# A change to a kernel

A Trainium2 kernel in raw Bass. Each change is traced through the code before it is run; then its result is given, and at the end why.

## The inputs

From the reference program:

~~~python
kernel_name = 'mk_decoder_preln_d1_seqx_r8_e365d6'
~~~

The reference program's inputs, by name, type and shape:

~~~text
x: float32 [8, 128, 512]
ctx_4096: float32 [8, 128, 512]
L0_attn_Wq: float32 [512, 512]
L0_attn_Wk: float32 [128, 512]
L0_attn_Wv: float32 [128, 512]
L0_attn_Wo: float32 [512, 512]
L0_xattn_Wq: float32 [512, 4096]
L0_xattn_Wk: float32 [512, 512]
L0_xattn_Wv: float32 [512, 512]
L0_xattn_Wo: float32 [4096, 512]
L0_ffn_gate_w: float32 [512, 8]
L0_ffn_up_w: float32 [512, 1024]
L0_ffn_down_w: float32 [1024, 512]
L0_ffn_fc1_w: float32 [512, 256]
L0_ffn_fc2_w: float32 [256, 512]
L0_ffn_expert_w: float32 [256, 256]
L0_ffn_ln_gamma: float32 [512]
L0_ffn_ln_beta: float32 [512]
~~~

## The kernel

This version passes the check below. Parts that the changes do not touch are left out, as marked.

~~~python
from contextlib import ExitStack
import numpy as np
import concourse.bass as bass
from concourse import mybir
F32 = mybir.dt.float32
F32R = mybir.dt.float32r
ALU = mybir.AluOpType
ACT = mybir.ActivationFunctionType
AX = mybir.AxisListType
P = 128
NB = 8
D = 512
KC = D // P
EPS = 1e-5
SH, SKV, SD = 32, 8, 16
SG = SH // SKV
S_SCALE = 1.0 / float(np.sqrt(SD))
MASKED = -float(2.0 ** 126)
XH, XKV, XD = 32, 4, 128
XG = XH // XKV
# ... lines 21 to 27 left out
def decoder_layer(nc, x, ctx, s_wq, s_wk, s_wv, s_wo, x_wq, x_wk, x_wv, x_wo, gate_w, up_w, down_w,
                  fc1_w, fc2_w, expert_w, gamma, beta, rope, out):
    with ExitStack() as stack:
# ... lines 31 to 33 left out
        for region, size in (("X", 16 * KB), ("XT", 32 * KB), ("WQ", 32 * KB), ("WO", 32 * KB),
# ... lines 35 to 38 left out
        def sb(name, region, kb, shape, dt=F32):
            return nc.alloc_sbuf_tensor_at(name, [P, *shape], dt, offset=at[region] + int(kb * KB))
# ... lines 41 to 45 left out
        rope_t = sb("rope_t", "C", 1, [4 * SD])
# ... lines 47 to 51 left out
        bd_mask = sb("bd_mask", "C", 1.53125, [SG])
        bd_half = sb("bd_half", "C", 1.9375, [2, SG])
# ... lines 54 to 59 left out
        XTh = sb("XTh", "XT", 0, [KC, NB * P], F32R)
        XTl = sb("XTl", "XT", 16, [KC, NB * P], F32R)
        SQh = sb("SQh", "WO", 0, [KC, D], F32R)
        SQl = sb("SQl", "WO", 8, [KC, D], F32R)
        SOh = sb("SOh", "WO", 16, [SG, D], F32R)
        SOl = sb("SOl", "WO", 24, [SG, D], F32R)
# ... lines 66 to 69 left out
        SKVh = sb("SKVh", "KV", 0, [KC, 2 * P], F32R)
        SKVl = sb("SKVl", "KV", 4, [KC, 2 * P], F32R)
# ... lines 72 to 94 left out
        VBW = P + SD
        Vbdh = sb("Vbdh", "F", 0, [SKV * VBW], F32R)
        Vbdl = sb("Vbdl", "F", 4.5, [SKV * VBW], F32R)
        OTh, OTl = PTah[:, 0, :], PTal[:, 0, :]
        rope_q1 = sb("rope_q1", "WQ", 12, [KC, P])
        rope_q2 = sb("rope_q2", "WQ", 14, [KC, P])
        q_rot = sb("q_rot", "WQ", 28, [KC, P])
        rope_k1 = sb("rope_k1", "WQ", 30, [P])
# ... lines 103 to 109 stand in the diff
        WQh = sb("WQh", "WQ", 0, [XG, KC, P], F32R)
        WQl = sb("WQl", "WQ", 16, [XG, KC, P], F32R)
        WOh = sb("WOh", "WO", 0, [XG, D], F32R)
        WOl = sb("WOl", "WO", 16, [XG, D], F32R)
        Qh = sb("Qh", "Q", 0, [2, XG, KEYS], F32R)
        Ql = sb("Ql", "Q", 16, [2, XG, KEYS], F32R)
        Oh = sb("Oh", "O", 0, [2, XG, P], F32R)
        Ol = sb("Ol", "O", 8, [2, XG, P], F32R)
        KV = sb("KV", "KV", 0, [3, 1024], F32R)
# ... lines 119 to 129 left out
        DNh = sb("DNh", "XT", 0, [IC, D], F32R)
        DNl = sb("DNl", "XT", 16, [IC, D], F32R)
# ... lines 132 to 159 left out
        kv_scratch = nc.dram_tensor("kv_scratch", (XKV, NB, P, 1024), F32, kind="Internal").ap()
        bank = [stack.enter_context(nc.psum_tensor(f"bank{i}", [P, 512], F32)) for i in range(8)]
        def split3(pe, dst, lh, ll, rh, rl, start, stop):
            pe.matmul(dst, lh, rh, start=start, stop=False)
            pe.matmul(dst, lh, rl, start=False, stop=False)
            return pe.matmul(dst, ll, rh, start=False, stop=stop)
        ld_x0, ld_x, ld_q, ld_kv, ld_o, ld_xk, ld_xv, ld_rope = (sem(n) for n in (
            "ld_x0", "ld_x", "ld_q", "ld_kv", "ld_o", "ld_xk", "ld_xv", "ld_rope"))
        ld_cx = [sem(f"ld_cx{i}") for i in range(4)]
        st_u = [sem(f"st_u{i}") for i in range(SLOTS)]
        g_const, g_rstd1, g_rstd, g_kbd, g_norm, g_xk, g_xv = (sem(n) for n in (
            "g_const", "g_rstd1", "g_rstd", "g_kbd", "g_norm", "g_xk", "g_xv"))
        pe_w, pe_xn, pe_ct, pe_ht, pe_qkv, pe_u, pe_qk, pe_s, pe_pt, pe_pv, pe_wo = (sem(n) for n in (
            "pe_w", "pe_xn", "pe_ct", "pe_ht", "pe_qkv", "pe_u", "pe_qk", "pe_s", "pe_pt", "pe_pv", "pe_wo"))
        a_w, a_xn, a_ct, a_ht, a_v, a_u, a_qk, a_exp, a_pt, a_o = (sem(n) for n in (
            "a_w", "a_xn", "a_ct", "a_ht", "a_v", "a_u", "a_qk", "a_exp", "a_pt", "a_o"))
        a_wog, a_xk, a_xv = sem("a_wog"), sem("a_xk"), sem("a_xv")
        v_ptl_half, v_ol_half = sem("v_ptl_half"), sem("v_ol_half")
        v_c, v_w, v_st, v_xn, v_xnl, v_ctl, v_htl, v_rt, v_qr, v_vl, v_ul, v_qkl, v_kbd, v_nb, \
            v_rec, v_ptl, v_ol, v_x2, v_st2, v_xn2 = (sem(n) for n in (
                "v_c", "v_w", "v_st", "v_xn", "v_xnl", "v_ctl", "v_htl", "v_rt", "v_qr", "v_vl", "v_ul",
# ... lines 181 to 226 left out
        def raw_view(slot, dst):
            v = raw[:, slot, :]
            if len(dst.shape) == 3:
                v = v.rearrange("p (k n) -> p k n", k=dst.shape[1])
            return v
        def targets(kind, i):
            if kind == "wo":
                return WOh[:, i, :], WOl[:, i, :]
# ... lines 235 to 255 stand in the diff
            return 1 + max(n for n, (kind, i, _, part, _) in enumerate(UNITS)
                           if part == 0 and i == (b if kind == "v" else b // 4))
        block = stack.enter_context(nc.Block())
# ... lines 259 to 268 stand in the diff
            sp.dma_start(rawO[:], s_wo.rearrange("(m p) n -> p m n", p=P)).then_inc(ld_o, 16)
            sp.dma_start(rawXV[:], x_wv.rearrange("(k p) n -> p k n", p=P)).then_inc(ld_xv, 16)
            sp.dma_start(x_res[:, 1:, :], x[1:].rearrange("b t d -> t b d")).then_inc(ld_x, 16)
            for b in range(4, NB):
                sp.wait_ge(pe_ct, b - 3)
                sp.dma_start(cx[:, b - 4, :], ctx[b]).then_inc(ld_cx[b - 4], 16)
            def store_unit(n):
                kind, i, g, part, _ = UNITS[n]
                slot = n % SLOTS
                sp.wait_ge(v_ul, n + 1)
                for hl in range(2):
                    src = f32(KVst[:, slot, hl, :])
                    if kind == "k":
                        at_k = hl * KEYS + part * P
                        sp.dma_start(kv_scratch[g, 4 * i:4 * i + 4, :, at_k:at_k + P].rearrange("b p n -> p b n"),
                                     src.rearrange("p (b n) -> p b n", n=P)).then_inc(st_u[slot], 16)
                    else:
                        at_v = (2 + hl) * KEYS + part * P
                        sp.dma_start(kv_scratch[:, i, :, at_v:at_v + P].rearrange("g p n -> p g n"),
                                     src.rearrange("p (g n) -> p g n", n=P)).then_inc(st_u[slot], 16)
            def stored(count):
                for slot in range(SLOTS):
                    sp.wait_ge(st_u[slot], stored_in(slot, count))
            for n in range(U_L0 - 3):
                store_unit(n)
# ... lines 294 to 309 stand in the diff
                store_unit(n)
            def first_loads(g):
                for n in range(4):
                    src = wo_src(g, n)
                    sp.wait_ge(b_g_w, W0 + WPG * g + n - 3)
                    sp.dma_start(raw[:, n, :], src).then_inc(b_ld[n], 16)
            first_loads(0)
            for n in range(U_E0 + 2, NU):
                store_unit(n)
            stored(NU)
            def group(g, last):
# ... lines 321 to 324 left out
                for k in range(DUOS):
                    for n, (step, kind, i) in enumerate(w_loads):
                        if step == k and n >= 4:
                            sp.wait_ge(b_g_w, W0 + WPG * g + n - 3)
                            dst = targets(kind, i)[0]
                            src = (wo_src(g, i) if kind == "wo" else wq_src(g + 1, i) if kind == "wq"
                                   else ffn_chunks[i][0])
                            sp.dma_start(raw_view(n % 4, dst), src).then_inc(b_ld[n % 4], 16)
                    if k == 26 and not last:
                        first_loads(g + 1)
                    for done, gg, b in kv_loads:
                        if done == k + 1:
                            sp.wait_ge(b_pe_pv, DUOS * g + done)
                            sp.dma_start(f32(KV[:, b % 3, :]), kv_scratch[gg, b]).then_inc(b_kv[b % 3], 16)
            for g in range(XKV):
                group(g, g == XKV - 1)
            sp.wait_ge(b_pe_wo, PB * NB * XKV + 1)
            sp.dma_start(gam[:], gamma.partition_broadcast(P)).then_inc(c_ld, 16)
            sp.dma_start(bet[:], beta.partition_broadcast(P)).then_inc(c_ld, 16)
            sp.sem_inc(c_out[0], 16)
            sp.sem_inc(c_out[1], 16)
            with sp.Fori(0, NB // 2) as c:
                for t in range(2):
                    tile = sp.snap(2 * c + t)
                    sp.wait_ge(c_v_n, 6 * c + 3 * t + 9)
                    sp.dma_start(out[tile], yo[:, t, :]).then_inc(c_out[t], 16)
            sp.wait_ge(c_out[0], 16 * (NB // 2) + 16)
            sp.wait_ge(c_out[1], 16 * (NB // 2) + 16)
        @block.gpsimd
        def _(gp):
# ... lines 355 to 368 left out
            gp.affine_select(out=bd_half[:], in_=bd_half[:], compare_op=ALU.is_ge, fill=0.0, base=0,
                             pattern=[[-64, 2], [-SD, SG]], channel_multiplier=1).then_inc(g_const, 1)
            gp.wait_ge(g_const, 7)
            gp.affine_select(out=bd_half[:], in_=bd_half[:], compare_op=ALU.is_ge, fill=0.0, base=SD - 1,
                             pattern=[[64, 2], [SD, SG]], channel_multiplier=-1).then_inc(g_const, 1)
            gp.wait_ge(g_const, 8)
            gp.tensor_tensor(bd_mask[:], bd_half[:, 0, :], bd_half[:, 1, :], ALU.add).then_inc(g_const, 1)
            def diagonal_keys(b, ms):
                for m in ms:
                    gp.wait_ge(a_qk, 2 * b + 2)
                    src = f32(KTh[:, m, :]).unsqueeze(1).to_broadcast([P, SG, P])
                    gp.tensor_tensor(Kbdh[:, m, :].rearrange("p (c k) -> p c k", c=SG), src,
                                     bd_mask[:].unsqueeze(2).to_broadcast([P, SG, P]), ALU.mult).then_inc(g_kbd, 1)
            def lo_part(src, count, dst, hi):
                gp.wait_ge(b_a_w, count)
                gp.tensor_tensor(dst, src, f32(hi), ALU.subtract).then_inc(b_g_w, 1)
            def first_wq_lo(h):
                lo_part(raw_first[:, h, :].rearrange("p (k n) -> p k n", k=KC), h + 1, WQl[:, h, :, :], WQh[:, h, :, :])
            def normalise(b, j):
                gp.wait_ge(v_rec, SKV * b + j + 1)
                pj = Pa[:, j % PS, :].rearrange("p (c k) -> p c k", c=SG)
                gp.tensor_tensor(pj, pj, a_rec[:, SG * j:SG * j + SG].unsqueeze(2).to_broadcast([P, SG, P]),
                                 ALU.mult).then_inc(g_norm, 1)
            def batch(b, last):
                for j in range(2, SKV):
# ... lines 394 to 407 left out
            for kc in range(KC):
                gp.wait_ge(a_xk, kc + 1)
                gp.tensor_tensor(XKl[:, kc, :], rawXK[:, kc, :], f32(XKh[:, kc, :]), ALU.subtract).then_inc(g_xk, 1)
            gp.wait_ge(g_const, 9)
            diagonal_keys(0, range(KC))
            for kc in range(KC):
                gp.wait_ge(a_xv, kc + 1)
                gp.tensor_tensor(XVl[:, kc, :], rawXV[:, kc, :], f32(XVh[:, kc, :]), ALU.subtract).then_inc(g_xv, 1)
# ... lines 416 to 432 left out
            def group(g, last):
                chunks = chunk_steps(last)
                def split_weights(k):
                    for n, (step, kind, i) in enumerate(chunks):
                        if step == k:
                            hi, lo = targets(kind, i)
                            lo_part(raw_view(n % 4, lo), W0 + WPG * g + n + 1, lo, hi)
                for k in range(DUOS):
                    if k + 2 < DUOS:
                        norm(g, k + 2)
                    elif not last:
# ... lines 444 to 446 left out
                    split_weights(k)
                split_weights(DUOS)
            for g in range(XKV):
                group(g, g == XKV - 1)
# ... lines 451 to 453 left out
                    gp.wait_ge(c_v_n, 6 * c + 6)
                    gp.tensor_tensor(xb[:, t, :], x_res[:, 2 * c + t, :], bet[:], ALU.add).then_inc(c_g_xb, 1)
                for t in range(2 if last else 4):
                    inv_std(4 * c + t + 3)
            with gp.Fori(0, NB // 2 - 1) as c:
                pair(c, False)
            pair(NB // 2 - 1, True)
        @block.tensor
# ... lines 462 to 474 stand in the diff
                pe.wait_ge(v_xn, b + 1)
                for kc in range(KC):
                    op = pe.transpose(bank[0][:, kc * P:(kc + 1) * P], xn[:, kc * P:(kc + 1) * P], ident[:])
                op.then_inc(pe_xn, 1)
            def q_product(kcs):
                for kc in kcs:
                    op = split3(pe, bank[1][:], xnTh[:, kc, :], xnTl[:, kc, :], SQh[:, kc, :], SQl[:, kc, :],
                                kc == 0, kc == KC - 1)
                if KC - 1 in kcs:
                    op.then_inc(pe_qkv, 1)
            def kv_product(kcs):
                for kc in kcs:
                    op = split3(pe, bank[0][:, 0:2 * P], xnTh[:, kc, :], xnTl[:, kc, :], SKVh[:, kc, :],
                                SKVl[:, kc, :], kc == 0, kc == KC - 1)
                if KC - 1 in kcs:
                    op.then_inc(pe_qkv, 1)
            def turn_qk(b):
                pe.wait_ge(v_qr, 2 * b + 2)
                for m in range(KC):
                    op = pe.transpose(bank[1][:, m * P:(m + 1) * P], q_rot[:, m, :], ident[:])
                op.then_inc(pe_qk, 1)
                for m in range(KC):
                    op = pe.transpose(bank[4][:, m * P:(m + 1) * P], kr[:, m * P:(m + 1) * P], ident[:])
                op.then_inc(pe_qk, 1)
            def turn_context(b):
                pe.wait_ge(ld_cx[b % 4], 16 * (b // 4) + 16)
                for kc in range(KC):
                    op = pe.transpose(bank[CBANK[b]][:, kc * P:(kc + 1) * P], cx[:, b % 4, kc * P:(kc + 1) * P], ident[:])
                op.then_inc(pe_ct, 1)
            def turn_latents(b):
                pe.wait_ge(v_xn2, b + 1)
# ... lines 506 to 517 stand in the diff
                                    XTh[:, kc, cols], XTl[:, kc, cols], kc == 0, kc == KC - 1)
                    else:
# ... lines 520 to 526 stand in the diff
                    pe.wait_ge(a_exp, SKV * b + 2 * m - 1)
                for bk, _ in halves:
                    pe.matmul(bk[:].rearrange("p (c k) -> p c k", c=SG), ident_r[:],
                              mask_r[:].unsqueeze(1).to_broadcast([P, SG, P]), start=True, stop=False)
                pe.wait_ge(g_kbd, KC * b + m + 1)
                for bk, rows in halves:
                    pe.matmul(bk[:], QTh[rows, m, :], Kbdh[rows, m, :], start=False, stop=False)
                pe.wait_ge(v_qkl, 2 * b + 1)
                for bk, rows in halves:
                    pe.matmul(bk[:], QTl[rows, m, :], Kbdh[rows, m, :], start=False, stop=False)
                pe.wait_ge(v_kbd, KC * b + m + 1)
                for bk, rows in halves:
                    pe.matmul(bk[:], QTh[rows, m, :], Kbdl[rows, m, :], start=False, stop=True).then_inc(pe_s, 1)
# ... lines 540 to 544 left out
                                XTh[:, kc, pair * KEYS:(pair + 1) * KEYS], XTl[:, kc, pair * KEYS:(pair + 1) * KEYS],
                                kc == 0, kc == KC - 1)
                op.then_inc(b_pe_q, 1)
            def first_queries(heads):
                for h in heads:
                    queries(h + 1, h, 0, QBANK[h // 2])
            def batch(b, last):
                def turn(j):
# ... lines 553 to 559 stand in the diff
                                          Pa[:, j % PS, c * P:(c + 1) * P], ident[:])
                    op.then_inc(pe_pt, 1)
                def values(j):
                    if j == SKV - 1:
                        for n, split in enumerate((v_ptl_half, v_ptl)):
                            pe.wait_ge(split, SKV * b + SKV if n else b + 1)
                            cols = slice(n * KEYS, (n + 1) * KEYS)
# ... lines 567 to 570 left out
                    pe.wait_ge(v_ptl, SKV * b + j + 1)
                    if j == 0:
                        pe.wait_ge(v_vl, b + 1)
                        pe.wait_ge(v_ul, U_B0 + 2 * b)
                    op = split3(pe, bank[7][:], Vbdh[:, j * P:(j + 1) * P], Vbdl[:, j * P:(j + 1) * P],
                                PTah[:, j % 2, :], PTal[:, j % 2, :], j == 0, False)
                for j in range(SKV):
# ... lines 578 to 584 stand in the diff
                            if b:
                                pe.wait_ge(v_htl, b)
                            else:
                                pe.wait_ge(v_ctl, 6)
                            turn_xn(b + 1)
                        scores(b, 2)
                    if j == 2 and not last:
                        pe.wait_ge(v_xnl, b + 2)
                        pe.wait_ge(v_ul, U_B0 + 2 * b + 1)
                        q_product((0, 1))
                    if j == 3:
                        scores(b, 3)
                        if not last:
                            q_product((2, 3))
                    if j == 4 and not last:
                        kv_product(range(KC))
# ... lines 601 to 607 stand in the diff
                        values(j - 1)
                values(SKV - 1)
                if not last:
# ... lines 611 to 617 stand in the diff
                    op = split3(pe, bank[6][:], OTh[:, g * P:(g + 1) * P], OTl[:, g * P:(g + 1) * P], SOh[:, g, :],
                                SOl[:, g, :], g == 0, g == SG - 1)
                op.then_inc(pe_wo, 1)
                if not last:
                    scores(b + 1, 1)
                unit(U_E0 - 1 if last else U_B0 + 2 * b + 1)
                if not last:
# ... lines 625 to 676 stand in the diff
                b, i = k // PB, k % PB
                slot = b % 3
                if i == 0:
                    pe.wait_ge(b_kv[slot], 16 * ((3 if slot < 2 else 2) * g + b // 3 + 1))
                if b % 2 == 0:
                    pe.wait_ge(b_v_q, 4 + 16 * g + 4 * (b // 2) - 4 + i + 1)
                for h in range(2):
# ... lines 684 to 709 left out
            unit(U_E0)
            unit(U_E0 + 1)
            pe.wait_ge(v_x2, NB)
            unit(U_E0 + 2)
            unit(U_E0 + 3)
            unit(U_E0 + 4)
# ... lines 716 to 718 left out
            pe.wait_ge(v_ul, U_E0 + 1)
# ... lines 720 to 730 left out
            def group(g, last):
                for k in range(DUOS):
                    if k + 2 < DUOS or not last:
                        if k + 2 < DUOS:
                            if k:
                                pe.wait_ge(b_a_exp, DUOS * g + k)
                            elif g:
# ... lines 738 to 751 left out
                    if k < DUOS - XG or not last:
                        if k % 2 == 0:
                            pe.wait_ge(b_v_q, 4 + 16 * g + k // 2)
                        if g == 0 and k == 0:
                            pe.wait_ge(v_ul, NU)
# ... lines 757 to 768 left out
            for g in range(XKV):
                group(g, g == XKV - 1)
            pe.wait_ge(b_g_w, W0 + WPG * (XKV - 1) + XG + NUP + NFC)
            pe.wait_ge(c_v_g0, 3)
            def pair(c, last):
# ... lines 774 to 785 left out
                for n in range(IC // 2):
# ... lines 787 to 799 left out
                    if n == 1:
                        pe.wait_ge(b_g_w, W0 + WPG * (XKV - 1) + XG + NUP + NFC + 1)
# ... lines 802 to 818 left out
                pe.wait_ge(b_g_w, W0 + WPG * (XKV - 1) + XG + NF)
                pe.wait_ge(b_v_x, NB * XKV + 1)
# ... lines 821 to 826 left out
                    op.then_inc(c_pe_y, 1)
            with pe.Fori(0, NB // 2 - 1) as c:
                pair(c, False)
            pair(NB // 2 - 1, True)
        @block.scalar
        def _(act):
            def hi(dst, src):
# ... lines 834 to 843 stand in the diff
            def xn_hi(b):
                act.wait_ge(pe_xn, b + 1)
                hi(xnTh[:], bank[0][:].rearrange("p (k n) -> p k n", k=KC)).then_inc(a_xn, 1)
            def values_hi(b):
                act.wait_ge(pe_qkv, 2 * b + 2)
                hi(Vbdh[:].rearrange("p (j c) -> p j c", c=VBW)[:, :, 0:SD],
                   bank[0][:, P:2 * P].rearrange("p (j d) -> p j d", j=SKV)).then_inc(a_v, 1)
            def qk_hi(b):
                act.wait_ge(pe_qk, 2 * b + 1)
                hi(QTh[:], bank[1][:].rearrange("p (k n) -> p k n", k=KC)).then_inc(a_qk, 1)
                act.wait_ge(pe_qk, 2 * b + 2)
                hi(KTh[:], bank[4][:].rearrange("p (k n) -> p k n", k=KC)).then_inc(a_qk, 1)
            def context_hi(b):
                act.wait_ge(pe_ct, b + 1)
                hi(XTh[:, :, b * P:(b + 1) * P],
                   bank[CBANK[b]][:].rearrange("p (k n) -> p k n", k=KC)).then_inc(a_ct, 1)
            def latents_hi(b):
                act.wait_ge(pe_ht, b + 1)
                act.wait_ge(pe_u, ctx_units(b))
                hi(XTh[:, :, b * P:(b + 1) * P], bank[0][:].rearrange("p (k n) -> p k n", k=KC)).then_inc(a_ht, 1)
            def unit_hi(n):
                act.wait_ge(pe_u, n + 1)
                if n >= SLOTS:
                    act.wait_ge(st_u[n % SLOTS], 32 * (n // SLOTS))
                hi(KVst[:, n % SLOTS, 0, :], bank[UNITS[n][4]][:]).then_inc(a_u, 1)
            def probs(b, j):
                act.wait_ge(v_nb, SKV * b + j + 1)
                if SKV * b + j >= PS:
                    act.wait_ge(pe_pt, SKV * b + j - PS + 1)
                for c in range(SG):
                    h = SG * j + c
                    op = act.activation(Pa[:, j % PS, c * P:(c + 1) * P], bank[2 + j % 3][:, c * P:(c + 1) * P],
                                        ACT.Exp, bias=a_nb[:, h:h + 1], scale=1.0, accum_out=a_sum[:, h:h + 1])
                op.then_inc(a_exp, 1)
            def first_wq(h):
                act.wait_ge(b_ld_first, 16 * XG)
                act.wait_ge(pe_s, SKV * NB)
                hi(WQh[:, h, :, :], raw_first[:, h, :].rearrange("p (k n) -> p k n", k=KC)).then_inc(b_a_w, 1)
            def batch(b, last):
                for j in range(SKV):
                    act.wait_ge(pe_pt, SKV * b + j + 1)
                    hi(PTah[:, j % 2, :], bank[5 + j % 2][:]).then_inc(a_pt, 1)
                    if j + 3 < SKV:
                        probs(b, j + 3)
                    if j == 0:
                        unit_hi(U_B0 + 2 * b)
                        if not last:
                            xn_hi(b + 1)
                    if j in LAST_STEPS and last:
                        unit_hi(LAST_STEPS[j])
                if not last:
                    qk_hi(b + 1)
                act.wait_ge(pe_pv, b + 1)
                hi(OTh, bank[7][:]).then_inc(a_o, 1)
                if not last:
                    values_hi(b + 1)
                    for j in range(3):
                        probs(b + 1, j)
# ... lines 902 to 914 stand in the diff
            act.wait_ge(ld_xk, 16)
# ... lines 916 to 946 stand in the diff
                act.wait_ge(b_ld[slot], 16 * loads)
                hi(hi_dst, raw_view(slot, hi_dst)).then_inc(b_a_w, 1)
            def probs_b(g, k):
                act.wait_ge(b_v_nb, DUOS * g + k + 1)
                for h in range(2):
                    op = act.activation(Pb[:, k % 4, h, :], bank[k % 3][:, h * KEYS:(h + 1) * KEYS], ACT.Exp,
                                        bias=b_nb[:, k % 4, h:h + 1], scale=X_SCALE,
# ... lines 954 to 959 left out
            for n in range(4):
                first_wq(4 + n)
                unit_hi(U_E0 + n)
            unit_hi(U_E0 + 4)
            act.wait_ge(pe_u, NU)
# ... lines 965 to 982 left out
            def group(g, last):
                chunks = chunk_steps(last)
                def split_weights(k):
                    for n, (step, kind, i) in enumerate(chunks):
                        if step == k:
                            if kind == "wo":
                                act.wait_ge(b_pe_wo, PB * NB * g + 1)
                            elif kind == "wq" or i < NUP:
                                act.wait_ge(b_pe_q, XG + DUOS * g + 17 + i)
                            elif i < NUP + NFC:
                                act.wait_ge(b_pe_s, DUOS * g + 24)
                            elif i == NUP + NFC:
                                act.wait_ge(b_pe_pv, DUOS * g + 24)
                            else:
                                act.wait_ge(b_pe_q, XG + DUOS * g + 24)
                            weight(n % 4, 4 * g + n // 4 + 1, targets(kind, i)[0])
                for k in range(DUOS):
                    act.wait_ge(b_pe_pt, DUOS * g + k + 1)
                    hi(PTh[:, k % 2, :], bank[3 + k % 2][:]).then_inc(b_a_pt, 1)
                    if k + 2 < DUOS:
# ... lines 1003 to 1011 stand in the diff
                split_weights(DUOS)
            for g in range(XKV):
                group(g, g == XKV - 1)
            def x3_hi(c):
                for t in range(2):
                    act.wait_ge(c_pe_x, 2 * c + t + 1)
                    hi(X3h[:, :, t * P:(t + 1) * P],
# ... lines 1019 to 1039 left out
        def _(dve):
            def lo(dst, src, hi_part):
                return dve.tensor_tensor(dst, src, f32(hi_part), ALU.subtract)
            dve.memset(f32(Vbdh[:]), 0.0).then_inc(v_c, 1)
            dve.memset(f32(Vbdl[:]), 0.0).then_inc(v_c, 1)
            dve.wait_ge(g_const, 6)
            dve.tensor_copy(ident_r[:], ident[:]).then_inc(v_c, 1)
            dve.tensor_copy(mask_r[:], mask_f[:]).then_inc(v_c, 1)
            def ln1_stats(b):
                dve.drain()
                dve.bn_stats(stats1[:], x_res[:, b, :])
                dve.drain()
                dve.bn_aggr(mv1[:], stats1[:])
                dve.drain()
# ... lines 1054 to 1064 stand in the diff
            def norm_stats(src, sem_st):
                dve.drain()
                dve.bn_stats(stats[:], src)
                dve.drain()
                dve.bn_aggr(mv[:], stats[:])
                dve.drain()
                dve.tensor_scalar(var_eps[:], mv[:, 1:2], EPS, None, ALU.add).then_inc(sem_st, 1)
            HD = SD // 2
# ... lines 1073 to 1081 left out
            def rotate(src, t1, t2, m, nh, table):
                cosf, sinf = rope_t[:, table:table + SD], rope_t[:, table + SD:table + 2 * SD]
                s4, a4, b4 = (t.rearrange("p (m h d) -> p m h d", m=m, d=SD) if len(t.shape) == 2 else
                              t.rearrange("p m (h d) -> p m h d", d=SD) for t in (src, t1, t2))
# ... lines 1086 to 1096 left out
            def rope_k_parts(b):
                dve.wait_ge(pe_qkv, 2 * b + 2)
                rotate(bank[0][:, 0:P], rope_k1[:], rope_k2[:], 1, SKV, 0)
            def rope_k_sum(b):
                dve.wait_ge(v_rt, 6 * b + 6)
                k1, k2 = (t[:].rearrange("p (j d) -> p j d", d=SD).unsqueeze(2).to_broadcast([P, SKV, SG, SD])
                          for t in (rope_k1, rope_k2))
                dve.tensor_tensor(kr[:].rearrange("p (j g d) -> p j g d", j=SKV, g=SG), k1, k2,
                                  ALU.add).then_inc(v_qr, 1)
            def values_lo(b):
                dve.wait_ge(a_v, b + 1)
                vv = [t[:].rearrange("p (j c) -> p j c", c=VBW)[:, :, 0:SD] for t in (Vbdl, Vbdh)]
                lo(vv[0], bank[0][:, P:2 * P].rearrange("p (j d) -> p j d", j=SKV), vv[1]).then_inc(v_vl, 1)
# ... lines 1110 to 1114 left out
            def diagonal_keys(b, ms):
                dve.wait_ge(v_qkl, 2 * b + 2)
                for m in ms:
                    dve.tensor_tensor(Kbdl[:, m, :].rearrange("p (c k) -> p c k", c=SG),
                                      f32(KTl[:, m, :]).unsqueeze(1).to_broadcast([P, SG, P]),
                                      bd_mask[:].unsqueeze(2).to_broadcast([P, SG, P]), ALU.mult).then_inc(v_kbd, 1)
            def context_lo(b):
                dve.wait_ge(a_ct, b + 1)
                cols = slice(b * P, (b + 1) * P)
                lo(XTl[:, :, cols], bank[CBANK[b]][:].rearrange("p (k n) -> p k n", k=KC),
                   XTh[:, :, cols]).then_inc(v_ctl, 1)
# ... lines 1126 to 1130 left out
            def unit_lo(n):
                dve.wait_ge(a_u, n + 1)
                lo(KVst[:, n % SLOTS, 1, :], bank[UNITS[n][4]][:], KVst[:, n % SLOTS, 0, :]).then_inc(v_ul, 1)
            def maxima(b, j):
                dve.wait_ge(pe_s, SKV * b + j + 1)
                hs = slice(SG * j, SG * j + SG)
                dve.tensor_reduce(a_nb[:, hs], bank[2 + j % 3][:].rearrange("p (c k) -> p c k", c=SG), AX.X,
                                  ALU.max, negate=True).then_inc(v_nb, 1)
            def reciprocals_a(b, j):
                dve.wait_ge(a_exp, SKV * b + j + 1)
                hs = slice(SG * j, SG * j + SG)
                dve.reciprocal(a_rec[:, hs], a_sum[:, hs]).then_inc(v_rec, 1)
            def batch(b, last):
                for j in range(SKV):
# ... lines 1145 to 1148 left out
                    dve.wait_ge(a_pt, SKV * b + j + 1)
                    if j < SKV - 1:
# ... lines 1151 to 1155 left out
                    if j < 4:
                        reciprocals_a(b, j + 2)
                    if j == 0:
                        unit_lo(U_B0 + 2 * b)
                    if last:
                        if j in LAST_STEPS:
                            unit_lo(LAST_STEPS[j])
                        if j in (3, 4):
                            reciprocals_a(b, j + 3)
# ... lines 1165 to 1171 left out
                    if j == 3:
                        rope_q(b + 1)
                        reciprocals_a(b, 6)
                    if j == 4:
                        rope_k_parts(b + 1)
                        reciprocals_a(b, 7)
# ... lines 1178 to 1182 left out
                dve.wait_ge(a_o, b + 1)
                for n, done in enumerate((v_ol_half, v_ol)):
                    cols = slice(n * KEYS, (n + 1) * KEYS)
                    lo(OTl[:, cols], bank[7][:, cols], OTh[:, cols]).then_inc(done, 1)
                if not last:
                    maxima(b + 1, 0)
                    diagonal_keys(b + 1, (1,))
                    maxima(b + 1, 1)
# ... lines 1191 to 1197 stand in the diff
                if not last:
                    reciprocals_a(b + 1, 1)
                    maxima(b + 1, 2)
                dve.wait_ge(g_rstd, b + 1)
                dve.tensor_scalar(xn2[:], x_res[:, b, :], mv[:, 0:1], rstd[:], ALU.subtract,
                                  ALU.mult).then_inc(v_xn2, 1)
                if not last:
                    diagonal_keys(b + 1, (2, 3))
                unit_lo(U_E0 - 1 if last else U_B0 + 2 * b + 1)
                latents_lo(b)
# ... lines 1208 to 1217 stand in the diff
            dve.wait_ge(ld_rope, 16)
# ... lines 1219 to 1238 stand in the diff
            unit_lo(3)
            dve.wait_ge(ld_x, 16)
            ln1_stats(1)
# ... lines 1242 to 1248 stand in the diff
                dve.wait_ge(b_pe_s, DUOS * g + k + 1)
                dve.tensor_reduce(b_max[:, k % 4, :], bank[k % 3][:].rearrange("p (h k) -> p h k", h=2), AX.X,
                                  ALU.max).then_inc(b_v_mx, 1)
                dve.wait_ge(b_v_mx, DUOS * g + k + 1)
                dve.tensor_scalar(b_nb[:, k % 4, :], b_max[:, k % 4, :], -X_SCALE, None, ALU.mult).then_inc(b_v_nb, 1)
            def reciprocals(g, k):
                dve.wait_ge(b_a_exp, DUOS * g + k + 1)
                dve.reciprocal(b_rec[:, k % 4, :], b_sum[:, k % 4, :]).then_inc(b_v_rec, 1)
# ... lines 1257 to 1278 left out
            for n in range(U_E0, NU):
                unit_lo(n)
# ... lines 1281 to 1323 left out
            for g in range(XKV):
                group(g, g == XKV - 1)
# ... lines 1326 to 1410 left out
~~~

## The check

Each version is built for the chip and then run in the instruction-level simulator with its race detector on. The run must end, and the outputs must be finite and agree with the reference within bounds. A version can fail by a data race, a semaphore race, a deadlock, NaN or inf, wrong values, a read of memory that it has not written, or a refusal by the build. The simulator fills memory that was never written with NaN and refuses most reads of bytes that still belong to an earlier tile.

## Change 1, to the kernel above

~~~diff
--- before.py
+++ after.py
@@ -103,7 +103,7 @@
         rope_k2 = sb("rope_k2", "WQ", 30.5, [P])
         rawQ = sb("rawQ", "O", 0, [KC, D])
         rawO = sb("rawO", "O", 8, [KC, D])
-        rawOg = sb("rawOg", "P", 0, [KC, D])
+        rawOg = sb("rawOg", "XT", 0, [KC, NB * P])
         rawKV = sb("rawKV", "P", 0, [2, D])
         rawXK = sb("rawXK", "Q", 8, [KC, D])
         rawXV = sb("rawXV", "Q", 24, [KC, D])
@@ -235,21 +235,21 @@
             if kind == "wq":
                 return WQh[:, i, :, :], WQl[:, i, :, :]
             return ffn_chunks[i][1:]
-        WBANK = (2, 3, 4, 5, 6, 7, 5, 0, 5, 0)
-        CBANK = (2, 3, 4, 5, 1, 0, 6, 1)
+        WBANK = (6, 7, 2, 3, 4, 5, 5, 0, 5, 1)
+        CBANK = (6, 7, 2, 3, 5, 0, 1, 6)
         QBANK = (2, 3, 5, 4)
         LN3_STEPS = (14, 16)
-        U_START = [("k", 0, g, 0, 6 + g % 2) for g in range(XKV)] + [("v", 0, None, 0, 7)]
+        U_START = [("k", 0, g, 0, 6 + g % 2) for g in range(XKV)]
         U_BATCH = [u for b in range(NB) for u in (
-            ("v", b + 1, None, 0, 1) if b < NB - 1 else ("v", 0, None, 1, 1),
+            ("v", b, None, 0, 1),
             ("k", 1, b, 0, 7) if b < XKV else ("k", 0, b - XKV, 1, 7))]
-        U_LAST = [("v", b, None, 1, (b + 1) % 2) for b in range(1, NB - 1)]
+        U_LAST = [("v", b, None, 1, b % 2) for b in range(NB - 1)]
         U_END = [("v", NB - 1, None, 1, 1)] + [("k", 1, g, 1, 7 - g % 2) for g in range(XKV)]
         UNITS = U_START + U_BATCH[:-1] + U_LAST + U_BATCH[-1:] + U_END
         NU = len(UNITS)
         U_B0, U_E0 = len(U_START), len(UNITS) - len(U_END)
         U_L0 = U_B0 + len(U_BATCH) - 1
-        LAST_STEPS = {2: U_L0, 4: U_L0 + 1, 5: U_L0 + 2, 6: U_L0 + 3, 7: U_L0 + 4}
+        LAST_STEPS = {1: U_L0, 2: U_L0 + 1, 4: U_L0 + 2, 5: U_L0 + 3, 6: U_L0 + 4, 7: U_L0 + 5}
         def stored_in(slot, count):
             return 32 * ((count - slot + SLOTS - 1) // SLOTS)
         def ctx_units(b):
@@ -259,10 +259,10 @@
         @block.sync
         def _(sp):
             sp.dma_start(x_res[:, 0, :], x[0]).then_inc(ld_x0, 16)
-            sp.dma_start(rope_t[:], rope).then_inc(ld_rope, 16)
-            sp.dma_start(rawQ[:], s_wq.rearrange("(m p) n -> p m n", p=P)).then_inc(ld_q, 16)
             sp.dma_start(rawKV[:, 0, :], s_wk).then_inc(ld_kv, 16)
             sp.dma_start(rawKV[:, 1, :], s_wv).then_inc(ld_kv, 16)
+            sp.dma_start(rawQ[:], s_wq.rearrange("(m p) n -> p m n", p=P)).then_inc(ld_q, 16)
+            sp.dma_start(rope_t[:], rope).then_inc(ld_rope, 16)
             for b in range(4):
                 sp.dma_start(cx[:, b, :], ctx[b]).then_inc(ld_cx[b], 16)
             sp.dma_start(rawXK[:], x_wk.rearrange("(k p) n -> p k n", p=P)).then_inc(ld_xk, 16)
@@ -294,16 +294,16 @@
             sp.wait_ge(pe_qkv, 2 * NB)
             for h in range(XG):
                 sp.dma_start(raw_first[:, h, :].rearrange("p (k n) -> p k n", k=KC), wq_src(0, h)).then_inc(b_ld_first, 16)
-            for n in range(U_L0 - 3, U_L0 + 2):
+            for n in range(U_L0 - 3, U_L0 + 3):
                 store_unit(n)
-            stored(U_L0 + 2)
+            stored(U_L0 + 3)
             for b in range(3):
                 sp.dma_start(f32(KV[:, b, :]), kv_scratch[0, b]).then_inc(b_kv[b], 16)
-            for n in range(U_L0 + 2, U_L0 + 5):
+            for n in range(U_L0 + 3, U_L0 + 6):
                 store_unit(n)
             sp.wait_ge(pe_pv, NB)
             sp.dma_start(gate_raw[:], gate_w.rearrange("(k p) n -> p k n", p=P)).then_inc(ld_gate, 16)
-            for n in range(U_L0 + 5, U_E0):
+            for n in range(U_L0 + 6, U_E0):
                 store_unit(n)
             sp.wait_ge(pe_ht, NB)
             for n in range(U_E0, U_E0 + 2):
@@ -462,13 +462,13 @@
         def _(pe):
             def turn_weights(n):
                 for m in range(KC):
-                    if n < 4:
-                        src = rawQ[:, m, n * P:(n + 1) * P]
+                    if n < 2:
+                        kc = 2 * n + m // 2
+                        src = rawKV[:, m % 2, kc * P:(kc + 1) * P]
                     elif n < 6:
-                        kc = 2 * (n - 4) + m // 2
-                        src = rawKV[:, m % 2, kc * P:(kc + 1) * P]
+                        src = rawQ[:, m, (n - 2) * P:(n - 1) * P]
                     else:
-                        src = rawOg[:, m, (n - 6) * P:(n - 5) * P]
+                        src = rawOg[:, m, (n - 2) * P:(n - 1) * P]
                     op = pe.transpose(bank[WBANK[n]][:, m * P:(m + 1) * P], src, ident[:])
                 op.then_inc(pe_w, 1)
             def turn_xn(b):
@@ -506,12 +506,16 @@
                 for kc in range(KC):
                     op = pe.transpose(bank[0][:, kc * P:(kc + 1) * P], xn2[:, kc * P:(kc + 1) * P], ident[:])
                 op.then_inc(pe_ht, 1)
-            def unit(n):
+            def unit(n, kcs=range(KC)):
                 kind, i, g, _, bk = UNITS[n]
                 before = [m for m in range(n) if UNITS[m][4] == bk]
                 if before:
                     pe.wait_ge(v_ul, before[-1] + 1)
-                for kc in range(KC):
+                for kc in kcs:
+                    if n == 0:
+                        pe.wait_ge(g_xk, kc + 1)
+                    if n == U_B0:
+                        pe.wait_ge(g_xv, kc + 1)
                     if kind == "k":
                         cols = slice(4 * i * P, (4 * i + 4) * P)
                         op = split3(pe, bank[bk][:], XKh[:, kc, g * XD:(g + 1) * XD], XKl[:, kc, g * XD:(g + 1) * XD],
@@ -520,7 +524,8 @@
                         cols = slice(i * P, (i + 1) * P)
                         op = split3(pe, bank[bk][:], XTh[:, kc, cols], XTl[:, kc, cols],
                                     XVh[:, kc, :], XVl[:, kc, :], kc == 0, kc == KC - 1)
-                op.then_inc(pe_u, 1)
+                if KC - 1 in kcs:
+                    op.then_inc(pe_u, 1)
             def scores(b, m):
                 halves = [(bank[2 + (2 * m + n) % 3], slice(64 * n, 64 * n + 64)) for n in range(2)]
                 if m:
@@ -553,7 +558,9 @@
                     pe.wait_ge(g_norm, SKV * b + j + 1)
                     if j >= 2:
                         pe.wait_ge(v_ptl, SKV * b + j - 1)
-                    elif j == 1 and b:
+                    elif b == 0:
+                        pe.wait_ge(v_ctl, (5, 8)[j])
+                    elif j == 1:
                         pe.wait_ge(v_x2, b)
                     for c in range(SG):
                         op = pe.transpose(bank[5 + j % 2][:, c * P:(c + 1) * P],
@@ -578,7 +585,7 @@
                     turn(j)
                     if j == 0:
                         if b == 0:
-                            pe.wait_ge(v_ctl, NB)
+                            pe.wait_ge(v_ctl, 7)
                         pe.wait_ge(v_qkl, 2 * b + 1)
                         unit(U_B0 + 2 * b)
                         if not last:
@@ -601,7 +608,7 @@
                     if j == 7 and not last:
                         turn_qk(b + 1)
                     if j in LAST_STEPS and last:
-                        if j == 2:
+                        if j == 1:
                             pe.wait_ge(v_htl, b)
                         unit(LAST_STEPS[j])
                     if j >= 1:
@@ -611,7 +618,7 @@
                     pe.wait_ge(a_exp, SKV * b + SKV)
                     scores(b + 1, 0)
                 else:
-                    unit(U_L0 + 5)
+                    unit(U_L0 + 6)
                 for g in range(SG):
                     if g % 2 == 0:
                         pe.wait_ge(v_ol if g else v_ol_half, b + 1)
@@ -625,52 +632,46 @@
                     pe.wait_ge(v_vl, b + 2)
                 else:
                     first_queries((0, 1))
-                    pe.wait_ge(v_ul, U_L0 + 5)
+                    pe.wait_ge(v_ul, U_L0 + 7)
                 turn_latents(b)
             pe.wait_ge(g_const, 6)
-            pe.wait_ge(ld_q, 16)
-            for n in range(4):
+            pe.wait_ge(ld_kv, 32)
+            for n in range(2):
                 turn_weights(n)
             turn_xn(0)
-            pe.wait_ge(ld_kv, 32)
-            for n in range(4, 6):
+            pe.wait_ge(ld_q, 16)
+            for n in range(2, 6):
                 turn_weights(n)
             for b in range(4):
                 pe.wait_ge(v_w, b + 1)
                 turn_context(b)
             pe.wait_ge(v_xnl, 1)
+            pe.wait_ge(v_w, 6)
             q_product(range(KC))
-            pe.wait_ge(v_w, 6)
             kv_product(range(KC))
             pe.wait_ge(v_ctl, 4)
-            pe.wait_ge(g_xk, KC)
-            unit(0)
-            turn_qk(0)
+            unit(0, (0, 1))
             pe.wait_ge(a_wog, KC)
             turn_weights(6)
+            turn_qk(0)
+            unit(0, (2, 3))
             unit(1)
+            pe.wait_ge(v_c, 4)
+            scores(0, 0)
             pe.wait_ge(v_vl, 1)
             turn_weights(7)
-            pe.wait_ge(v_c, 4)
-            scores(0, 0)
             pe.wait_ge(v_w, 7)
             turn_weights(8)
-            pe.wait_ge(v_w, 8)
             turn_weights(9)
             unit(2)
             scores(0, 1)
             unit(3)
+            pe.wait_ge(v_w, 10)
             turn_context(4)
-            pe.wait_ge(v_w, 10)
             turn_context(5)
+            turn_context(6)
             pe.wait_ge(v_ul, 3)
-            turn_context(6)
-            pe.wait_ge(v_ctl, 5)
             turn_context(7)
-            pe.wait_ge(g_xv, KC)
-            unit(4)
-            pe.wait_ge(v_ctl, 7)
-            pe.wait_ge(v_w, 10)
             for b in range(NB):
                 batch(b, b == NB - 1)
             def scores_b(g, k):
@@ -834,10 +835,10 @@
                 return act.activation(dst, src, ACT.Copy)
             def weight_a(n):
                 act.wait_ge(pe_w, n + 1)
-                if n < 4:
-                    dst = SQh[:, n, :]
+                if n < 2:
+                    dst = SKVh[:, 2 * n:2 * n + 2, :].rearrange("p k n -> p (k n)")
                 elif n < 6:
-                    dst = SKVh[:, 2 * (n - 4):2 * (n - 4) + 2, :].rearrange("p k n -> p (k n)")
+                    dst = SQh[:, n - 2, :]
                 else:
                     dst = SOh[:, n - 6, :]
                 hi(dst, bank[WBANK[n]][:]).then_inc(a_w, 1)
@@ -902,13 +903,13 @@
                 else:
                     for h in range(4):
                         first_wq(h)
-                    unit_hi(U_L0 + 5)
+                    unit_hi(U_L0 + 6)
                 unit_hi(U_E0 - 1 if last else U_B0 + 2 * b + 1)
                 latents_hi(b)
-            for n in range(4):
+            for n in range(2):
                 weight_a(n)
             xn_hi(0)
-            for n in range(4, 6):
+            for n in range(2, 6):
                 weight_a(n)
             for b in range(4):
                 context_hi(b)
@@ -916,31 +917,28 @@
             for kc in range(KC):
                 hi(XKh[:, kc, :], rawXK[:, kc, :]).then_inc(a_xk, 1)
             act.wait_ge(ld_o, 16)
-            act.wait_ge(pe_w, 6)
             for m in range(KC):
-                act.activation(rawOg[:, m, :].rearrange("p (g j d) -> p g j d", g=SG, j=SKV),
+                act.activation(rawOg[:, m, 4 * P:].rearrange("p (g j d) -> p g j d", g=SG, j=SKV),
                                rawO[:, m, :].rearrange("p (j g d) -> p g j d", j=SKV, g=SG),
                                ACT.Copy).then_inc(a_wog, 1)
-            unit_hi(0)
-            qk_hi(0)
-            weight_a(6)
             act.wait_ge(v_c, 2)
             values_hi(0)
-            unit_hi(1)
-            weight_a(7)
-            weight_a(8)
-            weight_a(9)
-            probs(0, 0)
-            unit_hi(2)
-            probs(0, 1)
+            weight_a(6)
+            qk_hi(0)
             act.wait_ge(ld_xv, 16)
             for kc in range(KC):
                 hi(XVh[:, kc, :], rawXV[:, kc, :]).then_inc(a_xv, 1)
+            unit_hi(0)
+            unit_hi(1)
+            probs(0, 0)
+            for n in range(7, 10):
+                weight_a(n)
+            unit_hi(2)
+            probs(0, 1)
             unit_hi(3)
+            probs(0, 2)
             for b in range(4, NB):
                 context_hi(b)
-            unit_hi(4)
-            probs(0, 2)
             for b in range(NB):
                 batch(b, b == NB - 1)
             def weight(slot, loads, hi_dst):
@@ -1003,9 +1001,9 @@
                         probs_b(g, k + 2)
                     elif not last:
                         probs_b(g + 1, k + 2 - DUOS)
-                    split_weights(k)
                     if k % 2 == 1 and (k < DUOS - XG or not last):
                         queries(4 + 16 * g + k // 2 + 1, (k % XG) // 2, (k // XG + 1) % 2)
+                    split_weights(k)
                     if k:
                         outputs(g, k - 1)
                 outputs(g, DUOS - 1)
@@ -1054,11 +1052,11 @@
                 dve.tensor_scalar(var1[:], mv1[:, 1:2], EPS, None, ALU.add).then_inc(v_st, 1)
             def weight_a(n):
                 dve.wait_ge(a_w, n + 1)
-                if n < 4:
-                    dst, h = SQl[:, n, :], SQh[:, n, :]
+                if n < 2:
+                    dst = SKVl[:, 2 * n:2 * n + 2, :].rearrange("p k n -> p (k n)")
+                    h = SKVh[:, 2 * n:2 * n + 2, :].rearrange("p k n -> p (k n)")
                 elif n < 6:
-                    dst = SKVl[:, 2 * (n - 4):2 * (n - 4) + 2, :].rearrange("p k n -> p (k n)")
-                    h = SKVh[:, 2 * (n - 4):2 * (n - 4) + 2, :].rearrange("p k n -> p (k n)")
+                    dst, h = SQl[:, n - 2, :], SQh[:, n - 2, :]
                 else:
                     dst, h = SOl[:, n - 6, :], SOh[:, n - 6, :]
                 lo(dst, bank[WBANK[n]][:], h).then_inc(v_w, 1)
@@ -1191,7 +1189,7 @@
                     values_lo(b + 1)
                     reciprocals_a(b + 1, 0)
                 else:
-                    unit_lo(U_L0 + 5)
+                    unit_lo(U_L0 + 6)
                 dve.wait_ge(pe_wo, b + 1)
                 dve.tensor_tensor(x_res[:, b, :], x_res[:, b, :], bank[6][:], ALU.add).then_inc(v_x2, 1)
                 norm_stats(x_res[:, b, :], v_st2)
@@ -1208,10 +1206,10 @@
             dve.wait_ge(ld_x0, 16)
             ln1_stats(0)
             ln1(0)
-            for n in range(4):
+            for n in range(2):
                 weight_a(n)
             ln1_lo(0)
-            for n in range(4, 6):
+            for n in range(2, 6):
                 weight_a(n)
             for b in range(4):
                 context_lo(b)
@@ -1219,20 +1217,19 @@
             rope_q(0)
             rope_k_parts(0)
             rope_k_sum(0)
-            unit_lo(0)
+            values_lo(0)
+            weight_a(6)
             qk_lo(0)
             dve.wait_ge(g_const, 9)
             diagonal_keys(0, (0, 1))
-            weight_a(6)
-            values_lo(0)
+            unit_lo(0)
             unit_lo(1)
-            weight_a(7)
             maxima(0, 0)
             maxima(0, 1)
-            weight_a(8)
-            weight_a(9)
+            for n in range(7, 10):
+                weight_a(n)
+            reciprocals_a(0, 0)
             diagonal_keys(0, (2, 3))
-            reciprocals_a(0, 0)
             unit_lo(2)
             reciprocals_a(0, 1)
             maxima(0, 2)
@@ -1242,7 +1239,6 @@
             for b in range(4, NB):
                 context_lo(b)
             ln1(1)
-            unit_lo(4)
             for b in range(NB):
                 batch(b, b == NB - 1)
             def maxima_b(g, k):
~~~

### Trace

1. Hunks in order.
- `rawOg` moves from region P to XT offset 0, shape [4, 1024]; columns 512:1024 are used.
- `WBANK`, `CBANK` renumbered. The start unit ("v",0) goes, batch b runs ("v",b,part 0), `U_LAST` grows to 7, `LAST_STEPS` gains j=1.
- SP: loads reordered; store ranges shift by one.
- PE: `turn_weights` does KV first; `unit` takes `kcs` and waits `g_xk`, `g_xv`; new `v_ctl` waits; prologue reordered; `pe.wait_ge(v_w, 8)` and `pe.wait_ge(v_ctl, 5)` removed.
- ACT: prologue reordered, `act.wait_ge(pe_w, 6)` removed; `split_weights(k)` moves after `queries`.
- DVE: prologue reordered, `unit_lo(4)` removed.

2. Unit numbers. U_B0=4, U_L0=19, U_LAST is 19..25, unit 26 is U_E0-1, U_E0=27, NU=32 (old: 5+15+6+1+5=32). U_LAST banks `b % 2` give 0,1,0,1,0,1,0. All three engines run 19..24 at j=1,2,4,5,6,7, then 25 (`U_L0 + 6`) and 26. SP stores 0..15, 16..21, 22..24, 25..26, 27..28, 29..31: no gap. `stored(U_L0 + 3)` covers unit 21, ("v",2,part 1), so the KV loads for b=0..2 find their value parts. Unit 19 reuses bank 0 behind `pe.wait_ge(v_htl, b)`, now at j=1. The last `turn_latents` writes bank 0 after `v_ul >= 26`, which is `unit_lo(25)`. The counts agree.

3. `rawOg` aliasing. Columns 512:1024 of each row are the XTh bytes of contexts 4..7; contexts 0..3 use 0:512. ACT writes them after `ld_o`; PE reads after `a_wog >= 4`. `context_hi(4)` overwrites after `pe_ct >= 5`, and `turn_context(4)` follows `v_w >= 10`, hence `pe_w >= 10`. The `pe_w >= 6` wait guarded `rawKV` in P, no longer shared. Read index (n-2)*128 gives 512..1023 for n=6..9, all written. The tensor is declared F32 and read by transposes, a legal operand.

4. First bank uses. Weights 0,1 take banks 6,7; weights 2..5 take 2,3,4,5. `turn_context(b)` waits `v_w >= b+1` and writes 6,7,2,3, the banks of weights 0..3. Each wait names the right reader. `q_product` waits `v_xnl >= 1` and `v_w >= 6`, covering SQ and SKV and bank 0's xn readers. `unit(0,(0,1))` on bank 6 waits `v_ctl >= 4` and `g_xk` per kc.

5. `turn_weights(6)` on bank 5 follows `v_w >= 6`. `turn_qk(0)` waits `v_qr >= 2`, set after the rope reads of banks 1 and 0, and bank 4 was freed by `v_w >= 5`. Does the split accumulation in bank 6 survive? The transposes between its halves write banks 5, 1, 4. The Trainium skill, PSUM — Partial Sum Buffer, says a first matmul clears the written-bits only in its own bank, so kc=2,3 still add.

6. Bank 0 readers. That page also counts ScalarE and VectorE reading one bank together as a collision. DVE `rope_k_parts(0)` reads `bank[0][:, 0:P]` after `pe_qkv >= 2`. ACT `values_hi(0)` waits `v_c >= 2` and `pe_qkv >= 2`, then reads `bank[0][:, P:2 * P]`. In the old order it stood after `qk_hi(0)`, whose `pe_qk` wait followed `v_qr >= 2`, so after the rope reads. Now it precedes `qk_hi(0)`. Its ACT predecessors wait `pe_ct`, `ld_xk`, `ld_o` only; none follows DVE's rotate. No semaphore orders the two reads of bank 0. Both are reads of disjoint bytes, so the question is whether the detector counts a read against a read; the check names PSUM bank conflicts among races.

7. Does a later wait close step 6? `values_lo(0)` waits `a_v >= 1`, but it comes after `rope_k_parts(0)` on DVE and orders only what follows. `rope_q(0)` and the body of `rotate` are left out; any wait there on `a_v` is implausible to rely on and is not assumed. On the printed lines the pair stays unordered.

8. `turn_weights(7)` writes bank 0 after `v_vl >= 1`, past all those readers. `turn_weights(8)` (bank 5) waits `v_w >= 7`. `turn_weights(9)` now writes bank 1 with no `v_w >= 8` wait. Bank 1's last readers are `qk_hi(0)` and `qk_lo(0)`; `scores(0, 0)` already waited `v_qkl >= 1` and `v_kbd >= 1`, which follows `v_qkl >= 2`. Closed by those waits.

9. `scores(0,0)` on banks 2,3 follows `v_ctl >= 4` and `v_c >= 4`. `scores(0,1)` on banks 4,2 waits `a_exp >= 1`, `g_kbd`. Deadlock test: ACT runs `probs(0,0)` after `unit_hi(1)`, needing `v_nb >= 1`; DVE `maxima(0,0)` follows `unit_lo(1)`; PE issues units 0,1 and `scores(0,0)` before weights 7..9. GpSimd's `diagonal_keys(0)` needs `a_qk >= 2`, which ACT gives before the XV copies. DVE's `maxima(0,2)` needs only `pe_s >= 3` from `scores(0,1)`, whose `v_kbd >= 2` came earlier. No cycle appears.

10. Contexts 4..7 take banks 5,0,1,6. `v_w >= 10` frees 5, 0, 1 (weights 8, 7, 9). Bank 6 waits `v_ul >= 3`, unit 2's low part. The removed `v_ctl >= 5` guarded bank 1 shared by contexts 4 and 7, no longer shared.

11. Batch 0. `turn(0)` writes bank 5 after `v_ctl >= 5` (context 4); `turn(1)` bank 6 after `v_ctl >= 8` (context 7). Unit 4 writes bank 1 after `v_ctl >= 7` (context 6) and `g_xv` per kc. `turn_xn(1)` waits `v_ctl >= 6` for bank 0, context 5. `scores(0,2)` writes banks 3,4 after `a_exp >= 3`, and ACT now gives `probs(0,2)` before the contexts. `values(0)` waits `v_ul >= 4`, unit 3 on bank 7. `q_product` waits `v_ul >= 5`, unit 4 on bank 1. ACT `context_hi(4)` needs `pe_ct >= 5`, which needs nothing from ACT after `weight_a(9)`. All ordered.

12. `ctx_units(b)`: the value unit for b is 4+2b, giving 5+2b; key units with i=1 reach unit 11, so b=4 gives 13. `latents_hi(b)` overwrites XTh after those reads. Unit 5 reads contexts 4..7 after `v_ctl >= 8`.

13. `first_queries((0, 1))` needs ACT `first_wq`, issued before `unit_hi(25)`; PE issued unit 25 earlier, so nothing blocks. In phase B, ACT `queries` at odd k now precedes `split_weights(k)`; the chunk steps and `queries` waits are left out, and the printed waits of `split_weights` are kept.

14. Weighing. Counts, aliasing and write-after-read pairs all close on printed waits, and no deadlock shows. The one open item is step 6: moving `values_hi(0)` ahead of `qk_hi(0)` leaves the ACT read of bank 0 unordered against the DVE read in `rope_k_parts(0)`, both released by `pe_qkv >= 2`, in the prologue. It holds on every schedule as a missing order, though it fails only if read-against-read bank conflicts are flagged. The forecast is a PSUM bank conflict, with a pass the close alternative.

Verdict before the run: it fails with a data race (chance of passing: 45 in 100).

### Result

The version failed with a data race.

~~~text
PsumBankConflict: PSUM bank conflict (core 0): DVE READ(bank0) and the earlier Activation READ(bank0) both use PSUM bank 0, partitions 0-31, and nothing orders them: the earlier instruction is Activation instruction #20 and engine DVE is only synchronized with Activation instructions through #11.
Prior Instruction I-9479 : ACT Activation wait:S[pe_qkv]>=2 out=[dt.float32r@Vbdh_99_set:[[1152, 128], [144, 8], [1, 16]]] in=[dt.float32@bank0_set+128:[[512, 128], [1, 128]], 0, 1, 0] func=ActivationFunctionType.Copy  update:S[a_v]++1
Current Instruction I-11612 : DVE TensorTensor wait:S[pe_qkv]>=2 out=[dt.float32@rope_k1_104_set:[[128, 128], [1, 128]]] in=[dt.float32@bank0_set:[[512, 128], [1, 128]], dt.float32@rope_t_52_set:[[64, 128], [1, 1], [0, 8], [1, 16]]] op=AluOpType.mult  update:S[v_rt]++1
~~~

## Trying a fix

Step 6 found this fault: Activation I-9479 is `values_hi(0)`, DVE I-11612 the first rotate product of `rope_k_parts(0)`. Both wait only `pe_qkv >= 2`. ACT needs the rope's completion; `v_qr >= 2` supplies it and keeps the new order.

~~~diff
--- before.py
+++ after.py
@@ -923,4 +923,5 @@
                                ACT.Copy).then_inc(a_wog, 1)
             act.wait_ge(v_c, 2)
+            act.wait_ge(v_qr, 2)
             values_hi(0)
             weight_a(6)
~~~

`rope_k_sum(0)` waits `v_rt >= 6` before it raises `v_qr`, so the new wait puts the rope reads of bank 0 before the ACT read. DVE reaches that sum before `values_lo(0)` and needs from ACT only earlier weights and contexts, so no cycle appears. The count of two is the one `turn_qk(0)` already uses. A second fault in the reordered prologue or left-out phase B lines remains the main risk. Chance of passing: 80 in 100.

The patched version passed the check.

The pass confirms the cure: the ACT read now waits for the rope sum. It was not run on a chip. Any overlap of `values_hi(0)` with the rope products and sum is given up; the new queue order stays. "only earlier weights and contexts" omits `xn_hi(0)`, on which `ln1_lo(0)` likely waits. The count in `v_rt` and the first of the two counts in `v_qr` rest on left-out lines of `rotate` and `rope_q`.

## Why change 1 failed

The rule comes from the Trainium skill, PSUM — Partial Sum Buffer: ScalarE and VectorE may not use one bank and quadrant at once. Before the change, `values_hi(0)` stood behind `qk_hi(0)`, hence behind `turn_qk(0)` and the rope reads. A chip would be harmed whenever the two reads overlap: that page reports a `PSUM_COLLISION` error and wrong data for colliding readers (not run on a chip here).

The trace in hindsight. Step 6 decided it, and the result settles the doubt of steps 6 and 14: read against read is flagged. Two phrases of step 6 are false. The first is "wait `pe_ct`, `ld_xk`, `ld_o` only"; earlier ACT instructions also wait `pe_w` (up to 6) and `pe_xn` (1). None follows the rope reads, so the finding stands. The second is "the check names PSUM bank conflicts among races"; the check as printed names a data race and a semaphore race, and no bank conflict. The result also settles step 7, which rested on left-out lines. Steps 4 (`ln1_lo`), 8 (`qk_lo`) and 13 (`queries`) rested on left-out lines too, so "all close on printed waits" in step 14 is false; the patched version passed with those lines as they were.

To carry over. When an access to a PSUM bank moves in its engine's queue, list the other engines' reads and writes of that bank in the same quadrants, and check that a wait chain still orders each pair. Reads of disjoint columns of one bank and quadrant still conflict.
